# A change to a kernel

A Trainium2 kernel in raw Bass. Each change is traced through the code before it is run; then its result is given, and at the end why.

## The inputs

From the reference program:

~~~python
kernel_name = 'mk_audio_tower_d1_tok_aud1d768_r4_21a514'
~~~

The reference program's inputs, by name, type and shape:

~~~text
x: float32 [64, 4000]
L0_tok_conv_w0: float32 [128, 1, 10]
L0_tok_ln_g0: float32 [128]
L0_tok_ln_b0: float32 [128]
L0_tok_conv_w1: float32 [128, 128, 3]
L0_tok_ln_g1: float32 [128]
L0_tok_ln_b1: float32 [128]
L0_tok_conv_w2: float32 [128, 128, 3]
L0_tok_ln_g2: float32 [128]
L0_tok_ln_b2: float32 [128]
L0_tok_conv_w3: float32 [128, 128, 3]
L0_tok_ln_g3: float32 [128]
L0_tok_ln_b3: float32 [128]
L0_tok_conv_w4: float32 [128, 128, 3]
L0_tok_ln_g4: float32 [128]
L0_tok_ln_b4: float32 [128]
L0_tok_conv_w5: float32 [128, 128, 2]
L0_tok_ln_g5: float32 [128]
L0_tok_ln_b5: float32 [128]
L0_tok_conv_w6: float32 [128, 128, 2]
L0_tok_ln_g6: float32 [128]
L0_tok_ln_b6: float32 [128]
L0_tok_fln_g: float32 [128]
L0_tok_fln_b: float32 [128]
L0_tok_proj_w: float32 [128, 192]
L0_tok_proj_b: float32 [192]
L0_attn_w_qkv: float32 [576, 192]
L0_attn_w_proj: float32 [192, 192]
L0_attn_b_proj: float32 [192]
L0_ffn_router_w: float32 [192, 8]
L0_ffn_w_gate: float32 [8, 192, 192]
L0_ffn_w_up: float32 [8, 192, 192]
L0_ffn_w_down: float32 [8, 192, 192]
L0_ffn_ws_gate: float32 [192, 768]
L0_ffn_ws_up: float32 [192, 768]
L0_ffn_ws_down: float32 [768, 192]
L0_ffn_sg_w: float32 [192, 1]
L0_ffn_sg_b: float32 [1]
~~~

## The kernel

This version passes the check below. Parts that the changes do not touch are left out, as marked.

~~~python
from contextlib import ExitStack
from math import sqrt
import numpy as np
import concourse.bass as bass
from concourse import mybir
ALU = mybir.AluOpType
ACT = mybir.ActivationFunctionType
F32 = mybir.dt.float32
BF16 = mybir.dt.bfloat16
F32R = mybir.dt.float32r
I32 = mybir.dt.int32
U32 = mybir.dt.uint32
AX = mybir.AxisListType
P = 128
BATCH, SAMPLES = 64, 4000
# ... lines 16 to 25 left out
SL = POS0 // SLICES
XROW = SAMPLES + STRIDE0
PARTS = 3
# ... lines 29 to 44 left out
TOK = BATCH * L6.pos
TT = TOK // P
SEQ = L6.pos
D, HEADS, DH = 192, 12, 16
KD = D // 96
LANDMARKS = 64
# ... lines 51 to 56 stand in the diff
    def done(self, ins):
        ins.then_inc(self.sem, 1)
        self.n += 1
    def settle(self):
        self.eng.wait_ge(self.sem, self.base + self.n)
    def at(self, base):
        self.base, self.n = base, 0
def newton_rsqrt(nc, steps, v, y, t, u):
    steps.done(nc.vector.tensor_scalar(y.bitcast(I32), v.bitcast(I32), -0.5, RSQRT_GUESS, ALU.mult, ALU.add))
    for _ in range(3):
        steps.settle()
        steps.done(nc.vector.tensor_tensor(t, v, y, ALU.mult))
        steps.settle()
        steps.done(nc.vector.scalar_tensor_tensor(out=u, in0=t, scalar=-0.5, in1=y, op0=ALU.mult, op1=ALU.mult))
        steps.settle()
        steps.done(nc.vector.scalar_tensor_tensor(out=y, in0=u, scalar=1.5, in1=y, op0=ALU.add, op1=ALU.mult))
    steps.settle()
def round_plan(last):
    order = []
    def conv(l, s, p, *between):
        order.append(("half", l, s, p))
        for step in between:
            step()
        order.append(("conv", l, s, p))
    def step(what, l, s, p=0):
        return lambda: order.append((what, l, s, p))
    var = lambda l, s, p: step("var", l, s, p)
    norm = lambda l, s: step("norm", l, s)
    rows = lambda l, s: step("rows", l, s)
    def scale(l, s, *chunks):
        def add():
# ... lines 88 to 94 left out
    def ahead(*batches):
        def add():
# ... lines 97 to 170 left out
    out, bank, held = [], 0, None
# ... lines 172 to 199 left out
def conv_tower(nc, io, res, top):
    body, per = round_plan(False)
    last, _ = round_plan(True)
    sem = lambda n: top.enter_context(nc.semaphore(n))
# ... lines 204 to 221 left out
    scaled = sem("scaled")
# ... lines 223 to 225 left out
    ident, h6, lnp = res["ident"], res["h6"], res["lnp"]
    with ExitStack() as ctx:
        sb = lambda n, s, d=F32: ctx.enter_context(nc.sbuf_tensor(n, s, d))
        ps = ctx.enter_context(nc.psum_tensor("ps", [P, 8, 512], F32))
        ypair = [ps[:, 0:2, :], ps[:, 2:4, :]]
        spread = [ps[:, 4, :], ps[:, 5, :]]
# ... lines 232 to 251 left out
        pick = sb("pick", [96, 8, P], BF16)
# ... lines 253 to 257 left out
        parts = sb("parts", [P, PARTS, K0, SL], BF16)
# ... lines 259 to 262 left out
        rows = sb("rows", [96, 2, 400], BF16)
        windows_dram = nc.dram_tensor("windows_dram", [ROUNDS, PARTS * K0, ROUND * POS0], BF16, kind="Internal").ap()
        tap = lambda k: phases[:, k % STRIDE0, k // STRIDE0:k // STRIDE0 + SL]
        def chunk(l, slot, c, r):
            L = LAYERS[l]
# ... lines 268 to 279 left out
        def source(l, slot, c, t):
            L = LAYERS[l]
# ... lines 282 to 304 left out
        def joined(l, s, p, r):
            L = LAYERS[l]
# ... lines 307 to 318 left out
        with nc.Block() as block:
# ... lines 320 to 396 left out
            def _(pe):
# ... lines 398 to 416 left out
                def run(plan, r, o):
                    for what, l, s, p, n in plan:
                        L = LAYERS.get(l)
# ... lines 420 to 473 left out
            def _(act):
# ... lines 475 to 483 left out
                def run(plan, r, o):
                    for what, l, s, p, n in plan:
                        L = LAYERS.get(l)
# ... lines 487 to 506 left out
            def _(dve):
# ... lines 508 to 578 left out
                def run(plan, r, o):
                    for what, l, s, p, n in plan:
                        L = LAYERS.get(l)
# ... lines 582 to 588 left out
                        elif what == "norm":
                            k, sl, wide = 4 * L.chunks, s, L.w
                            v, y, t, q, left = (x[0:wide, sl, 0:k] for x in (vs, rs, ts, us, rest))
                            part = lambda a: rparts[0:wide, sl, :, 32 * a:32 * a + L.chunks]
# ... lines 593 to 624 left out
class RowSums:
# ... lines 626 to 638 left out
    def by_term(self, buffers, i):
        batch = next(n for n, rows in enumerate(self.batches) if i in rows)
        places, wide = self.places(self.batches[batch])
        full = buffers[batch][:, 0:self.terms * wide].rearrange("p (k n) -> p k n", k=self.terms)[:, :, places[i]]
# ... lines 643 to 655 left out
class Before:
    def __init__(self, jobs=0, sums=0, reduced=0, copied=0, pooled=0):
        self.jobs, self.sums, self.reduced, self.copied, self.pooled = jobs, sums, reduced, copied, pooled
    def after(self, *jobs, times=1):
        add = lambda f: sum(f(j) for j in jobs)
        return Before(self.jobs + len(jobs) * times, self.sums + add(lambda j: len(j.batches)) * times, self.reduced + add(lambda j: len(j.reduced)) * times,
                      self.copied + add(lambda j: j.copied()) * times, self.pooled + add(lambda j: j.pooled) * times)
def normalise(nc, steps, src, dst, stats, mv, y, t, u):
    for i in range(TT):
        steps.done(nc.vector.bn_stats(stats[:, i, :], src[i]))
    steps.settle()
    for i in range(TT):
        steps.done(nc.vector.bn_aggr(mv[:, i, :], stats[:, i, :]))
    steps.settle()
    steps.done(nc.vector.tensor_scalar(mv[:, :, 1], mv[:, :, 1], EPS, None, ALU.add))
    steps.settle()
    steps.done(nc.vector.tensor_copy(stats[:, :, 0], mv[:, :, 1]))
    steps.settle()
    newton_rsqrt(nc, steps, stats[:, :, 0], y, t, u)
    for i in range(TT):
        steps.done(nc.vector.tensor_scalar(dst[i], src[i], mv[:, i, 0:1], y[:, i:i + 1], ALU.subtract, ALU.mult))
    steps.settle()
def turn(pe, ps, src, ident, done):
    for k in range(KD):
        for t in range(TT):
            mm = pe.transpose(ps[0:96, k, t * P:(t + 1) * P], src[:, t, 96 * k:96 * k + 96], ident[:, :])
    mm.then_inc(done, 1)
def attention(nc, io, res, top):
    sem = lambda n: top.enter_context(nc.semaphore(n))
    a_in = res["attention_in"]
# ... lines 686 to 701 left out
    share_ready = sem("share_ready")
    e_ready = sem("e_ready")
    out_lanes = sem("out_lanes")
    heads_ready = sem("heads_ready")
    R = SEQ + 1
# ... lines 707 to 714 stand in the diff
        y6, t6, u6 = sb("a_y6", [P, TT]), sb("a_t6", [P, TT]), sb("a_u6", [P, TT])
        xhat_t = sb("a_xhat_t", [96, KD, TOK])
        lanes = sb("lanes", [P, SEQ, 3, HL * DH])
        rowt = sb("rowt", [P, 2, HL * R * DH])
        for_pe = sb("for_pe", [P, 3 * HL * R * DH])
        norm6 = for_pe[:, 0:TOK].rearrange("p (t c) -> p t c", t=TT)
        norm6t = for_pe[:, TOK:2 * TOK]
        xhat = for_pe[:, 2 * TOK:2 * TOK + TT * D].rearrange("p (t c) -> p t c", t=TT)
# ... lines 723 to 725 left out
        scores = sb("scores", [P, HL, SEQ, SEQ])
        peak, epad, den, rden = (sb(n, [P, HL, SEQ]) for n in ("peak", "epad", "den", "rden"))
# ... lines 728 to 739 left out
        scoring = RowSums(DH, lambda i: HL * SEQ, [0, 1, 2], [3, 4, 5], [6, 7, 8, 9], [10, 11],
                          lambda i: grid(q_l[:, i, :]).unsqueeze(2).broadcast_to([P, HL, SEQ, DH]),
                          lambda i: k_l.rearrange("p j (h d) -> p h j d", d=DH), lambda i: scores[:, :, i, :])
# ... lines 743 to 760 left out
        lined = lambda x: x[:, :, :, :].rearrange("p h i j -> p (h i j)")
# ... lines 762 to 772 left out
        with nc.Block() as block:
            @block.tensor
            def _(pe):
                for t in range(TT):
                    mm = pe.transpose(pt[:, 0, t * P:(t + 1) * P], h6[:, t * P:(t + 1) * P], ident[:, :])
                mm.then_inc(turned, 1)
                pe.wait_ge(to_pe, 1)
                for t in range(TT):
                    mm = pe.transpose(pt[:, 1, t * P:(t + 1) * P], norm6[:, t, :], ident[:, :])
                mm.then_inc(turned, 1)
                pe.wait_ge(to_pe, 2)
                pe.wait_ge(a_in, 16 * LOADS)
                for t in range(TT):
                    mm = pe.matmul(pt[:, 2 + t // 4, (t % 4 // 2) * 512 + (t % 2) * D:(t % 4 // 2) * 512 + (t % 2) * D + D],
                                   norm6t[:, t * P:(t + 1) * P], proj_w[:, :], start=True, stop=True)
                mm.then_inc(projected, 1)
# ... lines 789 to 791 left out
                for t in range(TT):
                    for n in range(2):
                        if t >= 2:
                            pe.wait_ge(qkv_copied[n], 2 * (t - 1))
                        for k in range(KD):
                            mm = pe.matmul(pt[:, 2 + t % 2, n * 512:n * 512 + 288], xhat_t[:, k, t * P:(t + 1) * P],
                                           qkv_w[:, k, n * 288:(n + 1) * 288], start=(k == 0), stop=(k == KD - 1))
                    mm.then_inc(qkv_ready, 1)
                def sums(job, at):
                    for n, rows in enumerate(job.batches):
# ... lines 802 to 806 left out
                        for k in range(job.terms):
                            mm = pe.matmul(pt[:, n, 0:wide], ident[:, :], sum_buffers[n][:, k * wide:(k + 1) * wide],
                                           start=(k == 0), stop=(k == job.terms - 1))
                        mm.then_inc(pe_summed, 1)
# ... lines 811 to 818 left out
                for i in range(SEQ):
                    at = i % (SEQ // 2) * P
                    mm = pe.transpose(pt[0:96, i // (SEQ // 2), at:at + P], attn[:, i, :], ident[:, :])
                mm.then_inc(turned, 1)
                pe.wait_ge(to_pe, 5)
                pe.wait_ge(heads_ready, 2)
                for t in range(TT):
                    for k in range(KD):
                        mm = pe.matmul(pt[:, 2 + t // 4, (t % 4 // 2) * 512 + (t % 2) * D:(t % 4 // 2) * 512 + (t % 2) * D + D],
                                       xhat_t[:, k, t * P:(t + 1) * P], out_w[:, k, :], start=(k == 0), stop=(k == KD - 1))
                mm.then_inc(projected, 1)
            @block.gpsimd
            def _(pool):
                pool.memset(eye[:, :, :], 0.0).then_inc(eye_ready, 1)
                pool.wait_ge(eye_ready, 1)
                pool.affine_select(out=eye[:, :, :], in_=eye[:, :, :], compare_op=ALU.not_equal, fill=1.0, base=0,
                                   pattern=[[1, R], [-1, R]], channel_multiplier=0).then_inc(eye_ready, 1)
# ... lines 836 to 841 stand in the diff
                        pool.wait_ge(copied, at.copied)
                    for i in job.sum_pe_pool:
                        pool.tensor_tensor(job.by_term(sum_buffers, i), job.first(i), job.second(i),
                                           ALU.mult).then_inc(pool_multiplied, 1)
                    for i in job.by_pool:
                        pool.tensor_tensor(pooled_row(job, i), job.first(i), job.second(i), ALU.mult).then_inc(pool_multiplied, 1)
# ... lines 848 to 856 left out
                    multiply(squaring, at_iteration(n))
                    pool.wait_ge(cubic_ready, n + 1)
                    multiply(closing, at_iteration(n).after(squaring))
                multiply(applying, at_applying)
# ... lines 861 to 866 stand in the diff
                        act.copy(*to_lanes(t, odd, 0)).then_inc(qkv_copied[0], 1)
                def copies(job, at):
                    def mirror(rows):
                        for i in rows:
                            if i in job.mirrors():
                                act.wait_ge(row_done, at.reduced + job.reduced.index(i) + 1)
                                act.copy(*job.mirror(i)).then_inc(copied, 1)
                    def batch(n, rows):
                        act.wait_ge(pe_summed, at.sums + n + 1)
                        for to, src in job.copies(pt[:, n, :], rows):
                            act.copy(to, src).then_inc(copied, 1)
# ... lines 878 to 886 left out
                act.activation(scores[:, :, :, :], scores[:, :, :, :], ACT.Exp, scale=DH ** -0.5).then_inc(exp_done, 1)
                act.activation(epad[:, :, :], peak[:, :, :], ACT.Exp, scale=-(DH ** -0.5)).then_inc(exp_done, 1)
# ... lines 889 to 891 left out
                with act.Fori(0, PINV_ITERS) as n:
                    act.wait_ge(row_done, at_iteration(n).reduced)
                    act.wait_ge(copied, at_iteration(n).copied)
                    act.activation(lined(e34), lined(e1), ACT.Copy, scale=0.75).then_inc(share_ready, 1)
# ... lines 896 to 899 left out
                for half in range(2):
                    act.copy(*heads_turned(0, half)).then_inc(heads_ready, 1)
            @block.vector
            def _(dve):
# ... lines 904 to 908 left out
                nc.vector.tensor_copy(t6[:, :], y6[:, :]).then_inc(to_pe, 1)
                dve.wait_ge(turned, 2)
                nc.vector.tensor_scalar(norm6t[:, :], pt[:, 1, 0:TOK], lnp[:, 14:15], lnp[:, 15:16],
                                        ALU.mult, ALU.add).then_inc(to_pe, 1)
# ... lines 913 to 922 left out
                nc.vector.tensor_copy(t6[:, :], y6[:, :]).then_inc(to_pe, 1)
                dve.wait_ge(turned, 3)
                nc.vector.tensor_copy(xhat_t[:, :, :].rearrange("p k (i b) -> p k b i", i=SEQ),
                                      pt[0:96, 0:2, 0:TOK].rearrange("p k (b i) -> p k b i", i=SEQ)).then_inc(to_pe, 1)
                steps.done(nc.vector.tensor_tensor(hidden[:, :, :], hidden[:, :, :], out_b[:, :].unsqueeze(1)
                                                   .broadcast_to([P, TT, D]), ALU.add))
                def sums(job, at):
# ... lines 930 to 933 left out
                    for m in range(n + 1):
                        if m < n:
# ... lines 936 to 939 left out
                            products = rowt[:, m % 2, 0:job.width(i) * job.terms].rearrange(
# ... lines 941 to 994 left out
                nc.vector.tensor_scalar(norms[:, 1:2], norms[:, 1:2], scale[:, 0:1], PADS / LANDMARKS,
                                        ALU.max, ALU.add).then_inc(peaks, 1)
# ... lines 997 to 1003 left out
                steps.done(nc.vector.tensor_scalar(scale[:, 1:2], scale[:, 1:2], -1.0, None, ALU.mult))
                steps.settle()
                heads = lambda x: x[:, :, :, :].rearrange("p h i j -> p h (i j)")
                nc.vector.scalar_tensor_tensor(
                    out=heads(e1), in0=heads(e2), scalar=scale[:, 1:2],
                    in1=eye[:, :, :].rearrange("p i j -> p (i j)").unsqueeze(1).broadcast_to([P, HL, R * R]),
                    op0=ALU.mult, op1=ALU.add).then_inc(e_ready, 1)
# ... lines 1011 to 1013 left out
                with dve.Fori(0, PINV_ITERS) as n:
# ... lines 1015 to 1017 left out
                    nc.vector.scalar_tensor_tensor(out=lined(c4), in0=lined(e2), scalar=0.25, in1=lined(e34),
                                                   op0=ALU.mult, op1=ALU.add).then_inc(cubic_ready, 1)
# ... lines 1020 to 1024 left out
                nc.vector.tensor_tensor(attn[:, :, :].rearrange("p i (h d) -> p i h d", d=DH),
                                        wv[:, :, 1:R, :].rearrange("p h i d -> p i h d"),
                                        attn[:, :, :].rearrange("p i (h d) -> p i h d", d=DH), ALU.subtract).then_inc(out_lanes, 1)
                dve.wait_ge(turned, 4)
                steps.done(nc.vector.tensor_copy(*heads_turned(1, 0)))
                nc.vector.tensor_copy(*heads_turned(1, 1)).then_inc(to_pe, 1)
                dve.wait_ge(projected, 2)
# ... lines 1032 to 1042 stand in the diff
    iota_ready = sem("iota_ready")
    hi_ready = sem("hi_ready")
    lo_ready = sem("lo_ready")
# ... lines 1046 to 1081 stand in the diff
        wheref = sb("wheref", [P, TT, 8])
# ... lines 1083 to 1147 stand in the diff
                    for g in range(2):
                        act.copy(w_hi[:, m % SPLIT, g, :, :], whole(m, g)).then_inc(hi_ready, 1)
# ... lines 1150 to 1238 stand in the diff
def attention_weights(sp, io, res):
    halves = lambda x: x.rearrange("(k p) n -> p k n", k=KD)
    sp.dma_start(res["proj_w"][:, :], io["proj_w"]).then_inc(res["attention_in"], 16)
    sp.dma_start(res["qkv_w"][:, :, :], halves(io["qkv_w"])).then_inc(res["attention_in"], 16)
    sp.dma_start(res["out_w"][:, :, :], halves(io["out_w"])).then_inc(res["attention_in"], 16)
def expert_weights(nc, io, res, ctx):
# ... lines 1245 to 1264 stand in the diff
        conv_tower(nc, io, res, top)
        expert_weights(nc, io, res, top)
        attention(nc, io, res, top)
        experts(nc, io, res, top)
def kernel(**a):
    import concourse.bacc as bacc
    from concourse.bass_utils import run_bass_kernel_spmd
# ... lines 1272 to 1277 stand in the diff
        "w0": conv[0][:, 0, :],
        "w": np.concatenate([c.transpose(1, 2, 0) for c in conv[1:]], 1),
        "lnp": np.stack([g[n] for pair in names for n in pair], 1),
        "proj_w": g["L0_tok_proj_w"],
        "proj_b": g["L0_tok_proj_b"],
        "qkv_w": g["L0_attn_w_qkv"].T.reshape(D, 3, 2, D // 2).transpose(0, 2, 1, 3).reshape(D, 3 * D),
        "out_w": g["L0_attn_w_proj"].T,
# ... lines 1285 to 1292 stand in the diff
    io, sent = {}, {}
    for name, x in arrays.items():
        x = np.ascontiguousarray(x)
        sent[f"in_{name}"] = x
        io[name] = nc.dram_tensor(f"in_{name}", x.shape, mybir.dt.from_np(x.dtype), kind="ExternalInput").ap()
    io["out"] = nc.dram_tensor("out_tokens", (TOK, D), F32, kind="ExternalOutput").ap()
    audio_tower(nc, io)
    r = run_bass_kernel_spmd(nc, [sent], core_ids=[0])
    return r.results[0]["out_tokens"].reshape(BATCH, SEQ, D)
~~~

## The check

Each version is built for the chip and then run in the instruction-level simulator with its race detector on. The run must end, and the outputs must be finite and agree with the reference within bounds. A version can fail by a data race, a semaphore race, a deadlock, NaN or inf, wrong values, a read of memory that it has not written, or a refusal by the build. The simulator fills memory that was never written with NaN and refuses most reads of bytes that still belong to an earlier tile.

## Change 1, to the kernel above

~~~diff
--- before.py
+++ after.py
@@ -51,6 +51,8 @@
 PADS = LANDMARKS - SEQ
 PINV_ITERS = 6
 EXPERTS, HID, SHID = 8, 192, 768
+PICK_ROWS = 2 * 32 + EXPERTS + 1
+PICK_TILES = EXPERTS * HID // P + 1
 class Steps:
     def __init__(self, eng, sem):
         self.eng, self.sem, self.base, self.n = eng, sem, 0, 0
@@ -707,8 +709,11 @@
     HL = HEADS // 2
     ROOT = sqrt(PADS)
     ident, h6, lnp, hidden = (res[k] for k in ("ident", "h6", "lnp", "hidden"))
+    pick_ready = sem("pick_ready")
+    pick_copied = res["pick_copied"] = sem("pick_copied")
     with ExitStack() as ctx:
         sb = lambda n, s, d=F32: ctx.enter_context(nc.sbuf_tensor(n, s, d))
+        pick_f = sb("pick_f", [EXPERTS + 1, PICK_TILES, P])
         pt = ctx.enter_context(nc.psum_tensor("pt", [P, 4, 1024], F32))
         proj_w, qkv_w, out_w, proj_b, out_b = (res[k] for k in ("proj_w", "qkv_w", "out_w", "proj_b", "out_b"))
         stats, mv = sb("a_stats", [P, TT, 6]), sb("a_mv", [P, TT, 2])
@@ -836,6 +841,15 @@
                 pool.memset(smat[:, :, 0, :], ROOT / LANDMARKS).then_inc(eye_ready, 1)
                 pool.wait_ge(eye_ready, 3)
                 pool.memset(smat[:, :, 0, 0], PADS / LANDMARKS).then_inc(eye_ready, 1)
+                pool.memset(res["expert_pick"][:, :, :], 0.0).then_inc(pick_ready, 1)
+                pool.memset(pick_f[:, :, :], 1.0).then_inc(pick_ready, 1)
+                pool.wait_ge(pick_ready, 2)
+                starts = [[P, PICK_TILES], [1, P]]
+                pool.affine_select(out=pick_f[:, :, :], in_=pick_f[:, :, :], compare_op=ALU.is_ge, fill=0.0, base=0,
+                                   pattern=starts, channel_multiplier=-HID).then_inc(pick_ready, 1)
+                pool.wait_ge(pick_ready, 3)
+                pool.affine_select(out=pick_f[:, :, :], in_=pick_f[:, :, :], compare_op=ALU.is_ge, fill=0.0, base=HID - 1,
+                                   pattern=[[-P, PICK_TILES], [-1, P]], channel_multiplier=HID).then_inc(pick_ready, 1)
                 def multiply(job, at):
                     if at is not at_scoring:
                         pool.wait_ge(row_done, at.reduced)
@@ -861,6 +875,10 @@
             @block.scalar
             def _(act):
                 act.activation(warm[:, :], ident[:, 0:1], ACT.Exp)
+                act.copy(res["ident_b"][:, :], ident[:, :]).then_inc(pick_copied, 1)
+                act.wait_ge(pick_ready, 4)
+                for n in range(3):
+                    act.copy(res["expert_pick"][32 * n:32 * n + EXPERTS + 1, :, :], pick_f[:, :, :]).then_inc(pick_copied, 1)
                 for t in range(TT):
                     act.wait_ge(qkv_ready, t + 1)
                     for odd in range(2):
@@ -1032,11 +1050,15 @@
                 for out, bank in projected_tiles():
                     steps.done(nc.vector.tensor_tensor(out, out, bank, ALU.add))
                 steps.settle()
+X_TILES = ((0, 0), (1, P), (2, D - P))
 def experts(nc, io, res, top):
     sem = lambda n: top.enter_context(nc.semaphore(n))
     f_steps = sem("f_steps")
     f_pe = sem("f_pe")
     f_turned = sem("f_turned")
+    x_high = sem("x_high")
+    x_ready = sem("x_ready")
+    xt_ready = sem("xt_ready")
     routed = sem("routed")
     logits_ready = sem("logits_ready")
     f_exp = sem("f_exp")
@@ -1046,36 +1068,41 @@
     up_ready = sem("up_ready")
     silu_done = sem("silu_done")
     act_ready = sem("act_ready")
-    down_ready = sem("down_ready")
+    mix_parts = sem("mix_parts")
+    mix_turned = sem("mix_turned")
+    mix_copied = sem("mix_copied")
+    spread_ready = sem("spread_ready")
+    scaled = sem("f_scaled")
+    act_hi = sem("act_hi")
+    act_lo = sem("act_lo")
+    down_in = sem("down_in")
+    down_hi = sem("down_hi")
+    down_lo = sem("down_lo")
+    down_done = sem("down_done")
+    cross_done = sem("cross_done")
+    out_ready = sem("out_ready")
+    main_added = sem("main_added")
     summed = sem("summed")
     out_done = sem("out_done")
     N_HID = EXPERTS * HID + SHID
     MT = N_HID // P
     ROUTED_T = EXPERTS * HID // P
-    ident, hidden = res["ident"], res["hidden"]
-    gate_w, up_w, down_w, router_w, gate_b = (res[k] for k in ("gate_w", "up_w", "down_w", "router_w", "gate_b"))
-    def parts_of(unit):
-        if unit == 0:
-            return [(ROUTED_T + i, 0, P) for i in range(SHID // P)]
-        a, b = (unit - 1) * HID, unit * HID
-        out = []
-        while a < b:
-            end = min(b, (a // P + 1) * P)
-            out.append((a // P, a % P, a % P + end - a))
-            a = end
-        return out
+    NE = EXPERTS + 1
+    HALF = TOK // 2
+    REST = D - P
+    ident, ident_b, hidden, pick = (res[k] for k in ("ident", "ident_b", "hidden", "expert_pick"))
+    gate_w, up_w, router_w, gate_b = (res[k] for k in ("gate_w", "up_w", "router_w", "gate_b"))
     with ExitStack() as ctx:
         sb = lambda n, s, d=F32: ctx.enter_context(nc.sbuf_tensor(n, s, d))
         pf = ctx.enter_context(nc.psum_tensor("pf", [P, 4, 1024], F32))
         stats, mv = sb("f_stats", [P, TT, 6]), sb("f_mv", [P, TT, 2])
         y6, t6, u6 = sb("f_y6", [P, TT]), sb("f_t6", [P, TT]), sb("f_u6", [P, TT])
-        xhat = sb("f_xhat", [P, TT, D])
-        xhat_t = sb("f_xhat_t", [96, KD, TOK])
-        x_hi, x_lo = sb("x_hi", [96, KD, TOK], F32R), sb("x_lo", [96, KD, TOK], F32R)
+        x = [sb(f"x_pack{j}", [P, TOK], F32R) for j in range(3)]
         SPLIT = 4
-        w_hi, w_lo = (sb(n, [96, SPLIT, 2, KD, P], F32R) for n in ("w_hi", "w_lo"))
+        w_hi = sb("w_hi", [P, SPLIT, 2, 3, P], F32R)
+        LOWS = 3
+        w_lo = sb("w_lo", [P, LOWS, 2, 2, P], F32R)
         whole = lambda m, g: (gate_w, up_w)[g][:, :, m * P:(m + 1) * P]
-        NE = EXPERTS + 1
         logit, prob = sb("logit", [P, TT, NE]), sb("prob", [P, TT, NE])
         top = sb("top", [P, TT, 8])
         where = sb("where", [P, TT, 8], U32)
@@ -1083,65 +1110,133 @@
         iota_i, iota_f = sb("iota_i", [P, 8], I32), sb("iota_f", [P, 8])
         one, two = sb("one", [P, TT, 8]), sb("two", [P, TT, 8])
         peak, total = sb("f_peak", [P, TT]), sb("f_total", [P, TT])
-        mix = sb("mix", [P, TT, NE])
-        silu = sb("silu", [P, 2, TOK])
+        mix, left = sb("mix", [P, TT, NE]), sb("mix_left", [P, TT, NE])
+        parts = sb("mix_parts_b", [P, TT, PICK_ROWS], BF16)
+        mix_t = sb("mix_t", [PICK_ROWS, TOK], BF16)
+        silu = [sb("silu", [P, TOK]), res["h6"]]
         acts = sb("acts", [P, MT, TOK])
+        HIGH = 3
+        high, low = sb("acts_hi", [P, HIGH, TOK], F32R), sb("acts_lo", [P, HIGH, TOK], F32R)
+        w_both = sb("down_both", [P, MT, 2, D], F32R)
+        w_high, w_low = w_both[:, :, 0, :], w_both[:, :, 1, :]
+        lined = lambda a, b: acts[:, a:b, :].rearrange("p a c -> p (a c)")
+        xhat = lined(0, 2).rearrange("p (t c) -> p t c", t=TT)
+        xt = acts[:, 2:4, :]
+        DOWN_AT = ROUTED_T
+        down_w = lined(DOWN_AT, MT)[:, 0:MT * D].rearrange("p (t c) -> p t c", t=MT)
+        cross = acts[:, 0:2, :].rearrange("p a c -> p (a c)")[:, 0:TT * D].rearrange("p (t c) -> p t c", t=TT)
+        halves = lambda v: v.rearrange("p (n c) -> p n c", n=2)
+        slot = lambda m: 2 * ((m + 1) % 2)
+        gate_out = lambda m: pf[:, slot(m), :]
+        up_out = lambda m: pf[:, slot(m) + 1, :]
+        in_use = lambda v: halves(v)[:, :, 0:HALF]
+        raw = pf[:, 1, 896:896 + TT * NE]
+        spread = pf[:, 2, :]
+        sums_of = lambda t: (pf[:, 3, :], pf[:, 0, :], pf[:, 1, :])[t // 2][:, t % 2 * 512:t % 2 * 512 + 2 * D]
+        full = lambda m: acts[:, m, :]
+        DOWN_FIRST, DOWN_STEPS = 5, 6
+        DOWN_EACH = MT // DOWN_STEPS
+        down_part = lambda n: slice(n * DOWN_EACH, (n + 1) * DOWN_EACH)
         with nc.Block() as block:
             @block.sync
             def _(sp):
+                sp.dma_start(down_w, io["down_w"].rearrange("(t p) n -> p t n", p=P)).then_inc(down_in, 16)
                 for t in range(TT):
-                    sp.wait_ge(summed, TT * EXPERTS + t + 1)
+                    sp.wait_ge(summed, t + 1)
                     sp.dma_start(io["out"][t * P:(t + 1) * P, :], hidden[:, t, :]).then_inc(out_done, 16)
                 sp.wait_ge(out_done, 16 * TT)
             @block.gpsimd
             def _(pool):
                 pool.iota(iota_i[:, :], pattern=[[1, 8]], base=0, channel_multiplier=0).then_inc(iota_ready, 1)
+                pool.memset(parts[:, :, :], 0.0).then_inc(iota_ready, 1)
                 for m in range(MT):
-                    if m >= SPLIT:
-                        pool.wait_ge(up_ready, m - SPLIT + 1)
+                    if m >= LOWS:
+                        pool.wait_ge(up_ready, m - LOWS + 1)
                     for g in range(2):
                         pool.wait_ge(hi_ready, 2 * m + g + 1)
-                        pool.tensor_tensor(w_lo[:, m % SPLIT, g, :, :], whole(m, g), w_hi[:, m % SPLIT, g, :, :].bitcast(F32),
+                        rounded, left_over = w_hi[:, m % SPLIT, g, :, :], w_lo[:, m % LOWS, g, :, :]
+                        pool.tensor_tensor(left_over[:, 0, :], whole(m, g)[:, 0, :], rounded[:, 0, :].bitcast(F32), ALU.subtract)
+                        pool.tensor_tensor(left_over[0:REST, 1, :], whole(m, g)[0:REST, 1, :], rounded[0:REST, 1, :].bitcast(F32),
                                            ALU.subtract).then_inc(lo_ready, 1)
+                    if DOWN_FIRST <= m < DOWN_FIRST + DOWN_STEPS:
+                        tiles = down_part(m - DOWN_FIRST)
+                        pool.wait_ge(down_hi, m - DOWN_FIRST + 1)
+                        pool.tensor_tensor(w_low[:, tiles, :], down_w[:, tiles, :], w_high[:, tiles, :].bitcast(F32),
+                                           ALU.subtract).then_inc(down_lo, 1)
+                for t in range(TT):
+                    pool.wait_ge(cross_done, t + 1)
+                    pool.wait_ge(main_added, t + 1)
+                    pool.tensor_tensor(hidden[:, t, :], hidden[:, t, :], cross[:, t, :], ALU.add).then_inc(summed, 1)
+            def spread_tile(pe, tile):
+                for n in range(2):
+                    mm = pe.matmul(spread[:, n * 512:n * 512 + HALF], pick[:, tile, :], mix_t[:, n * HALF:(n + 1) * HALF],
+                                   start=True, stop=True)
+                mm.then_inc(spread_ready, 1)
             @block.tensor
             def _(pe):
                 pe.wait_ge(f_pe, 1)
-                turn(pe, pf, xhat, ident, f_turned)
-                pe.wait_ge(f_pe, 2)
-                pe.wait_ge(res["f_in"], 16 * res["f_loads"])
-                for t in range(TT):
-                    for k in range(KD):
-                        mm = pe.matmul(pf[:, 2, t * NE:(t + 1) * NE], xhat_t[:, k, t * P:(t + 1) * P], router_w[:, k, :],
-                                       start=(k == 0), stop=(k == KD - 1))
-                mm.then_inc(routed, 1)
-                pe.wait_ge(f_pe, 4)
+                pe.wait_ge(res["pick_copied"], 4)
+                for j, a in reversed(X_TILES):
+                    for t in range(TT):
+                        mm = pe.transpose(pf[:, j, t * P:(t + 1) * P], xhat[:, t, a:a + P], ident[:, :])
+                    mm.then_inc(f_turned, 1)
+                pe.wait_ge(x_high, 2)
+                pe.wait_ge(x_ready, 2)
                 for m in range(MT):
                     if m == 1:
-                        pe.wait_ge(logits_ready, 1)
+                        pe.wait_ge(xt_ready, 2)
+                        for t in range(TT):
+                            tokens = slice(t * P, (t + 1) * P)
+                            pe.matmul(raw[:, t * NE:(t + 1) * NE], xt[:, 0, tokens], router_w[:, 0, :], start=True, stop=False)
+                            mm = pe.matmul(raw[:, t * NE:(t + 1) * NE], xt[0:REST, 1, tokens], router_w[0:REST, 1, :],
+                                           start=False, stop=True)
+                        mm.then_inc(routed, 1)
                     if m >= 2:
                         pe.wait_ge(act_ready, m - 1)
+                    if m == MT - 2:
+                        pe.wait_ge(mix_parts, 3)
+                        for t in range(TT):
+                            mm = pe.matmul(up_out(m)[0:PICK_ROWS, t * P:(t + 1) * P], parts[:, t, :], ident_b[:, :], start=True, stop=True)
+                        mm.then_inc(mix_turned, 1)
                     pe.wait_ge(lo_ready, 2 * (m + 1))
-                    for g in range(2):
-                        hi, lo = w_hi[:, m % SPLIT, g, :, :], w_lo[:, m % SPLIT, g, :, :]
+                    for g, out in enumerate((gate_out(m), up_out(m))):
+                        if g == 1 and m == 1:
+                            pe.wait_ge(logits_ready, 1)
+                        if g == 1 and m == MT - 2:
+                            pe.wait_ge(mix_copied, 1)
+                        hi, lo = w_hi[:, m % SPLIT, g, :, :], w_lo[:, m % LOWS, g, :, :]
+                        products = [(hi[:, 0, :], x[0]), (hi[:, 1, :], x[1]), (hi[:, 2, :], x[2]), (lo[:, 0, :], x[0]),
+                                    (lo[0:REST, 1, :], x[1][0:REST, :])]
                         for n in range(2):
-                            products = [(w, x, k) for w, x in ((hi, x_hi), (hi, x_lo), (lo, x_hi)) for k in range(KD)]
-                            for j, (w, x, k) in enumerate(products):
-                                mm = pe.matmul(pf[:, 2 * (m % 2) + g, n * 512:n * 512 + TOK // 2], w[:, k, :],
-                                               x[:, k, n * TOK // 2:(n + 1) * TOK // 2],
+                            for j, (w, moving) in enumerate(products):
+                                mm = pe.matmul(out[:, n * 512:n * 512 + HALF], w, moving[:, n * HALF:(n + 1) * HALF],
                                                start=(j == 0), stop=(j == len(products) - 1))
+                        if g == 0 and m == MT - 1:
+                            pe.wait_ge(silu_done, MT - 1)
+                            spread_tile(pe, 0)
                     mm.then_inc(up_ready, 1)
-                for unit in range(NE):
-                    for t in range(TT):
-                        n = unit * TT + t
-                        if unit == 0:
-                            pe.wait_ge(act_ready, MT)
-                        if n >= 8:
-                            pe.wait_ge(summed, n - 7)
-                        rows = parts_of(unit)
-                        for j, (tile, a, b) in enumerate(rows):
-                            mm = pe.matmul(pf[:, n % 8 // 2, (n % 2) * 512:(n % 2) * 512 + D], acts[a:b, tile, t * P:(t + 1) * P],
-                                           down_w[a:b, tile, :], start=(j == 0), stop=(j == len(rows) - 1))
-                        mm.then_inc(down_ready, 1)
+                pe.wait_ge(scaled, 1)
+                spread_tile(pe, 1)
+                pe.wait_ge(act_ready, MT)
+                pe.wait_ge(down_lo, DOWN_STEPS)
+                for m in range(MT):
+                    if 2 <= m + 2 <= ROUTED_T:
+                        pe.wait_ge(scaled, m + 2)
+                        spread_tile(pe, m + 2)
+                    pe.wait_ge(act_lo, m + 1)
+                    stationary = lambda v, t: v[:, t * P:(t + 1) * P]
+                    hi, lo = high[:, m % HIGH, :], low[:, m % HIGH, :]
+                    if m < MT - 1:
+                        for t in range(TT):
+                            out = sums_of(t)
+                            pe.matmul(out, stationary(hi, t), w_both[:, m, :, :].rearrange("p a n -> p (a n)"), start=(m == 0), stop=False)
+                            mm = pe.matmul(out[:, 0:D], stationary(lo, t), w_high[:, m, :], start=False, stop=False)
+                        mm.then_inc(down_done, 1)
+                    else:
+                        for t in range(TT):
+                            out = sums_of(t)
+                            pe.matmul(out, stationary(hi, t), w_both[:, m, :, :].rearrange("p a n -> p (a n)"), start=False, stop=False)
+                            pe.matmul(out[:, 0:D], stationary(lo, t), w_high[:, m, :], start=False, stop=True).then_inc(out_ready, 1)
             @block.scalar
             def _(act):
                 def rounded(m):
@@ -1150,89 +1245,132 @@
                 act.wait_ge(res["f_in"], 16 * res["f_loads"])
                 for m in range(SPLIT - 1):
                     rounded(m)
+                act.wait_ge(f_turned, 2)
+                act.copy(x[1][:, :], pf[:, 1, 0:TOK]).then_inc(x_high, 1)
+                act.wait_ge(f_turned, 3)
+                act.copy(x[0][:, :], pf[:, 0, 0:TOK]).then_inc(x_high, 1)
+                act.copy(xt[:, 0, :], pf[:, 0, 0:TOK]).then_inc(xt_ready, 1)
+                act.copy(xt[0:REST, 1, :], pf[0:REST, 1, 0:TOK]).then_inc(xt_ready, 1)
                 act.wait_ge(logits_ready, 1)
                 act.activation(prob[:, :, :], logit[:, :, :], ACT.Exp).then_inc(f_exp, 1)
                 for m in range(MT):
                     act.wait_ge(up_ready, m + 1)
                     if m >= 2:
                         act.wait_ge(act_ready, m - 1)
-                    act.activation(silu[:, m % 2, :].rearrange("p (n c) -> p n c", n=2),
-                                   pf[:, 2 * (m % 2), :].rearrange("p (n c) -> p n c", n=2)[:, :, 0:TOK // 2],
-                                   ACT.Silu).then_inc(silu_done, 1)
+                    act.activation(halves(silu[m % 2][:, :]), in_use(gate_out(m)), ACT.Silu).then_inc(silu_done, 1)
                     if m + SPLIT - 1 < MT:
                         rounded(m + SPLIT - 1)
+                    if DOWN_FIRST <= m < DOWN_FIRST + DOWN_STEPS:
+                        tiles = down_part(m - DOWN_FIRST)
+                        act.wait_ge(down_in, 16)
+                        act.copy(w_high[:, tiles, :], down_w[:, tiles, :]).then_inc(down_hi, 1)
+                for m in range(MT):
+                    act.wait_ge(scaled, m + 1)
+                    if m >= HIGH:
+                        act.wait_ge(down_done, m - HIGH + 1)
+                    act.copy(high[:, m % HIGH, :], full(m)).then_inc(act_hi, 1)
+                for t in range(TT):
+                    act.wait_ge(out_ready, t + 1)
+                    act.copy(cross[:, t, :], sums_of(t)[:, D:2 * D]).then_inc(cross_done, 1)
             @block.vector
             def _(dve):
                 steps = Steps(dve, f_steps)
-                tile = lambda x: [x[:, t, :] for t in range(TT)]
-                normalise(nc, steps, tile(hidden), tile(xhat), stats, mv, y6[:, :], t6[:, :], u6[:, :])
-                nc.vector.tensor_copy(t6[:, :], y6[:, :]).then_inc(f_pe, 1)
+                over = lambda v, n=8: v.unsqueeze(2).broadcast_to([P, TT, n])
+                def gated(m):
+                    dve.wait_ge(silu_done, m + 1)
+                    if m == DOWN_AT:
+                        dve.wait_ge(down_lo, DOWN_STEPS)
+                    nc.vector.tensor_tensor(halves(full(m)), halves(silu[m % 2][:, :]), in_use(up_out(m)), ALU.mult).then_inc(act_ready, 1)
+                def shared_out(m):
+                    dve.wait_ge(act_ready, m + 1)
+                    dve.wait_ge(spread_ready, min(m, ROUTED_T) + 1)
+                    nc.vector.tensor_tensor(halves(full(m)), halves(full(m)), in_use(spread), ALU.mult).then_inc(scaled, 1)
+                def remainder(m):
+                    dve.wait_ge(act_hi, m + 1)
+                    nc.vector.tensor_tensor(low[:, m % HIGH, :], full(m), high[:, m % HIGH, :].bitcast(F32), ALU.subtract).then_inc(act_lo, 1)
+                normalise(nc, steps, [hidden[:, t, :] for t in range(TT)], [xhat[:, t, 0:D] for t in range(TT)], stats, mv,
+                          y6[:, :], t6[:, :], u6[:, :])
+                nc.vector.tensor_copy(xhat[:, :, D:2 * P], xhat[:, :, 0:2 * P - D]).then_inc(f_pe, 1)
                 dve.wait_ge(f_turned, 1)
-                nc.vector.tensor_copy(xhat_t[:, :, :], pf[0:96, 0:2, 0:TOK]).then_inc(f_pe, 1)
-                dve.wait_ge(f_pe, 2)
-                nc.vector.tensor_copy(x_hi[:, :, :], xhat_t[:, :, :]).then_inc(f_pe, 1)
-                dve.wait_ge(f_pe, 3)
-                nc.vector.tensor_tensor(x_lo[:, :, :], xhat_t[:, :, :], x_hi[:, :, :].bitcast(F32), ALU.subtract).then_inc(f_pe, 1)
+                steps.done(nc.vector.tensor_copy(x[2][:, :], pf[:, 2, 0:TOK]))
+                steps.settle()
+                nc.vector.tensor_tensor(x[2][:, :], pf[:, 2, 0:TOK], x[2][:, :].bitcast(F32), ALU.subtract).then_inc(x_ready, 1)
+                dve.wait_ge(x_high, 1)
+                nc.vector.tensor_tensor(x[1][REST:P, :], pf[REST:P, 1, 0:TOK], x[1][REST:P, :].bitcast(F32), ALU.subtract).then_inc(x_ready, 1)
                 dve.wait_ge(res["f_in"], 16 * res["f_loads"])
                 dve.wait_ge(routed, 1)
-                raw = pf[:, 2, 0:TT * NE].rearrange("p (t e) -> p t e", t=TT)
-                over = lambda x, n=8: x.unsqueeze(2).broadcast_to([P, TT, n])
-                steps.done(nc.vector.tensor_reduce(peak[:, :], raw[:, :, 0:EXPERTS], AX.X, ALU.max))
-                steps.settle()
-                steps.done(nc.vector.tensor_tensor(logit[:, :, 0:EXPERTS], raw[:, :, 0:EXPERTS], over(peak[:, :]), ALU.subtract))
-                nc.vector.tensor_scalar(logit[:, :, EXPERTS], raw[:, :, EXPERTS], gate_b[:, 0:1], -1.0, ALU.add, ALU.mult)\
+                scores = raw.rearrange("p (t e) -> p t e", t=TT)
+                steps.done(nc.vector.tensor_reduce(peak[:, :], scores[:, :, 0:EXPERTS], AX.X, ALU.max))
+                steps.settle()
+                steps.done(nc.vector.tensor_tensor(logit[:, :, 0:EXPERTS], scores[:, :, 0:EXPERTS], over(peak[:, :]), ALU.subtract))
+                nc.vector.tensor_scalar(logit[:, :, EXPERTS], scores[:, :, EXPERTS], gate_b[:, 0:1], -1.0, ALU.add, ALU.mult)\
                     .then_inc(logits_ready, 1)
+                gated(0)
                 dve.wait_ge(f_exp, 1)
                 steps.done(nc.vector.tensor_reduce(total[:, :], prob[:, :, 0:EXPERTS], AX.X, ALU.add))
                 steps.done(nc.vector.tensor_scalar(peak[:, :], prob[:, :, EXPERTS], 1.0, None, ALU.add))
                 steps.settle()
                 steps.done(nc.vector.reciprocal(total[:, :], total[:, :]))
-                steps.done(nc.vector.reciprocal(mix[:, :, 0], peak[:, :]))
+                steps.done(nc.vector.reciprocal(mix[:, :, EXPERTS], peak[:, :]))
                 steps.settle()
                 steps.done(nc.vector.tensor_tensor(prob[:, :, 0:EXPERTS], prob[:, :, 0:EXPERTS], over(total[:, :]), ALU.mult))
                 steps.settle()
                 for t in range(TT):
                     steps.done(nc.vector.max(top[:, t, :], prob[:, t, 0:EXPERTS]))
                 steps.settle()
+                gated(1)
                 for t in range(TT):
                     steps.done(nc.vector.max_index(where[:, t, :], top[:, t, :], prob[:, t, 0:EXPERTS]))
                 steps.done(nc.vector.tensor_tensor(total[:, :], top[:, :, 0], top[:, :, 1], ALU.add))
-                dve.wait_ge(iota_ready, 1)
+                dve.wait_ge(iota_ready, 2)
                 steps.done(nc.vector.tensor_copy(iota_f[:, :], iota_i[:, :]))
                 steps.settle()
                 steps.done(nc.vector.tensor_copy(wheref[:, :, :], where[:, :, :]))
                 steps.done(nc.vector.reciprocal(peak[:, :], total[:, :]))
                 steps.settle()
+                gated(2)
                 steps.done(nc.vector.tensor_tensor(top[:, :, :], top[:, :, :], over(peak[:, :]), ALU.mult))
                 each = iota_f[:, :].unsqueeze(1).broadcast_to([P, TT, 8])
                 steps.done(nc.vector.tensor_tensor(one[:, :, :], each, over(wheref[:, :, 0]), ALU.is_equal))
                 steps.done(nc.vector.tensor_tensor(two[:, :, :], each, over(wheref[:, :, 1]), ALU.is_equal))
-                steps.done(nc.vector.tensor_scalar(total[:, :], mix[:, :, 0], -1.0, 1.0, ALU.mult, ALU.add))
+                steps.done(nc.vector.tensor_scalar(total[:, :], mix[:, :, EXPERTS], -1.0, 1.0, ALU.mult, ALU.add))
                 steps.settle()
                 steps.done(nc.vector.tensor_tensor(one[:, :, :], one[:, :, :], over(top[:, :, 0]), ALU.mult))
                 steps.done(nc.vector.tensor_tensor(two[:, :, :], two[:, :, :], over(top[:, :, 1]), ALU.mult))
                 steps.settle()
                 steps.done(nc.vector.tensor_tensor(one[:, :, :], one[:, :, :], two[:, :, :], ALU.add))
                 steps.settle()
-                steps.done(nc.vector.tensor_tensor(mix[:, :, 1:NE], one[:, :, :], over(total[:, :]), ALU.mult))
-                for m in range(MT):
-                    dve.wait_ge(silu_done, m + 1)
-                    two_halves = lambda x: x.rearrange("p (n c) -> p n c", n=2)
-                    nc.vector.tensor_tensor(two_halves(acts[:, m, :]), two_halves(silu[:, m % 2, :]),
-                                            two_halves(pf[:, 2 * (m % 2) + 1, :])[:, :, 0:TOK // 2], ALU.mult).then_inc(act_ready, 1)
-                steps.settle()
-                for unit in range(NE):
-                    for t in range(TT):
-                        n = unit * TT + t
-                        dve.wait_ge(down_ready, n + 1)
-                        if unit:
-                            dve.wait_ge(summed, n - TT + 1)
-                        nc.vector.scalar_tensor_tensor(out=hidden[:, t, :], in0=pf[:, n % 8 // 2, (n % 2) * 512:(n % 2) * 512 + D],
-                                                       scalar=mix[:, t, unit:unit + 1], in1=hidden[:, t, :],
-                                                       op0=ALU.mult, op1=ALU.add).then_inc(summed, 1)
+                steps.done(nc.vector.tensor_tensor(mix[:, :, 0:EXPERTS], one[:, :, :], over(total[:, :]), ALU.mult))
+                steps.settle()
+                gated(3)
+                value = mix
+                for n in range(3):
+                    part = parts[:, :, 32 * n:32 * n + NE]
+                    nc.vector.tensor_copy(part, value[:, :, :]).then_inc(mix_parts, 1)
+                    if n < 2:
+                        dve.wait_ge(mix_parts, n + 1)
+                        steps.done(nc.vector.tensor_tensor(left[:, :, :], value[:, :, :], part, ALU.subtract))
+                        steps.settle()
+                        value = left
+                for m in range(4, MT - 3):
+                    gated(m)
+                dve.wait_ge(mix_turned, 1)
+                nc.vector.tensor_copy(mix_t[:, :], up_out(MT - 2)[0:PICK_ROWS, 0:TOK]).then_inc(mix_copied, 1)
+                gated(MT - 3)
+                gated(MT - 2)
+                shared_out(0)
+                gated(MT - 1)
+                remainder(0)
+                for m in range(1, MT):
+                    shared_out(m)
+                    remainder(m)
+                for t in range(TT):
+                    dve.wait_ge(out_ready, t + 1)
+                    nc.vector.tensor_tensor(hidden[:, t, :], hidden[:, t, :], sums_of(t)[:, 0:D], ALU.add).then_inc(main_added, 1)
 def shared_tensors(nc, ctx):
     sb = lambda n, s, d=F32: ctx.enter_context(nc.sbuf_tensor(n, s, d))
-    return {"ident": sb("ident", [P, P]), "h6": sb("h6", [P, TOK]), "lnp": sb("lnp", [P, 16]),
+    return {"ident": sb("ident", [P, P]), "ident_b": sb("ident_b", [P, P], BF16),
+            "expert_pick": sb("expert_pick", [PICK_ROWS, PICK_TILES, P], BF16), "h6": sb("h6", [P, TOK]), "lnp": sb("lnp", [P, 16]),
             "proj_w": sb("proj_w", [CH, D]), "qkv_w": sb("qkv_w", [96, KD, 3 * D]),
             "out_w": sb("out_w", [96, KD, D]),
             "attention_in": ctx.enter_context(nc.semaphore("attention_in"))}
@@ -1245,20 +1383,19 @@
     sb = lambda n, s, d=F32: ctx.enter_context(nc.sbuf_tensor(n, s, d))
     N = EXPERTS * HID + SHID
     res.update(hidden=sb("hidden", [P, TT, D]), proj_b=sb("proj_b", [P, D]), out_b=sb("out_b", [P, D]),
-               gate_w=sb("gate_w", [96, KD, N]), up_w=sb("up_w", [96, KD, N]), down_w=sb("down_w", [P, N // P, D]),
-               router_w=sb("router_w", [96, KD, EXPERTS + 1]), gate_b=sb("gate_b", [P, 1]),
+               gate_w=sb("gate_w", [P, 3, N]), up_w=sb("up_w", [P, 3, N]),
+               router_w=sb("router_w", [P, 2, EXPERTS + 1]), gate_b=sb("gate_b", [P, 1]),
                f_in=ctx.enter_context(nc.semaphore("experts_in")), f_loads=5)
     with nc.Block() as block:
         @block.sync
         def _(sp):
-            halves = lambda x: x.rearrange("(k p) n -> p k n", k=KD)
             for bias in ("proj_b", "out_b"):
                 sp.dma_start(res[bias][:, :], io[bias].partition_broadcast(P)).then_inc(res["attention_in"], 16)
-            sp.dma_start(res["gate_w"][:, :, :], halves(io["gate_w"])).then_inc(res["f_in"], 16)
-            sp.dma_start(res["up_w"][:, :, :], halves(io["up_w"])).then_inc(res["f_in"], 16)
-            sp.dma_start(res["router_w"][:, :, :], halves(io["router_w"])).then_inc(res["f_in"], 16)
+            sp.dma_start(res["gate_w"][:, :, :], io["gate_w"]).then_inc(res["f_in"], 16)
+            sp.dma_start(res["up_w"][:, :, :], io["up_w"]).then_inc(res["f_in"], 16)
+            sp.dma_start(res["router_w"][:, 0, :], io["router_w"][0:P, :]).then_inc(res["f_in"], 16)
+            sp.dma_start(res["router_w"][0:D - P, 1, :], io["router_w"][P:D, :]).then_inc(res["f_in"], 16)
             sp.dma_start(res["gate_b"][:, :], io["gate_b"].partition_broadcast(P)).then_inc(res["f_in"], 16)
-            sp.dma_start(res["down_w"][:, :, :], io["down_w"].rearrange("(t p) n -> p t n", p=P)).then_inc(res["f_in"], 16)
 def audio_tower(nc, io):
     with ExitStack() as top:
         res = shared_tensors(nc, top)
@@ -1272,6 +1409,7 @@
     g = {k: np.asarray(v) for k, v in a.items()}
     conv = [g[f"L0_tok_conv_w{i}"] for i in range(7)]
     names = [(f"L0_tok_ln_g{i}", f"L0_tok_ln_b{i}") for i in range(7)] + [("L0_tok_fln_g", "L0_tok_fln_b")]
+    packed = lambda x: np.stack([np.concatenate([x, x], 0)[a:a + P] for _, a in X_TILES], 1)
     by_hidden = lambda x: x.transpose(1, 0, 2).reshape(D, EXPERTS * HID)
     arrays = {
         "x": np.pad(g["x"], ((0, 0), (0, STRIDE0))),
@@ -1285,8 +1423,8 @@
         "out_b": g["L0_attn_b_proj"],
         "router_w": np.concatenate([g["L0_ffn_router_w"], g["L0_ffn_sg_w"]], 1),
         "gate_b": g["L0_ffn_sg_b"],
-        "gate_w": np.concatenate([by_hidden(g["L0_ffn_w_gate"]), g["L0_ffn_ws_gate"]], 1),
-        "up_w": np.concatenate([by_hidden(g["L0_ffn_w_up"]), g["L0_ffn_ws_up"]], 1),
+        "gate_w": packed(np.concatenate([by_hidden(g["L0_ffn_w_gate"]), g["L0_ffn_ws_gate"]], 1)),
+        "up_w": packed(np.concatenate([by_hidden(g["L0_ffn_w_up"]), g["L0_ffn_ws_up"]], 1)),
         "down_w": np.concatenate([g["L0_ffn_w_down"].reshape(EXPERTS * HID, D), g["L0_ffn_ws_down"]], 0),
     }
     nc = bacc.Bacc("TRN2", target_bir_lowering=False, num_devices=1)
~~~

### Trace

1. Hunks in order.
- Constants: `PICK_ROWS` = 73, `PICK_TILES` = 13.
- `attention`: semaphores `pick_ready`, `pick_copied`; SBUF `pick_f` [9,13,128]. Pool builds `pick_f` and zeroes `expert_pick`; ACT fills `ident_b` and rows 0, 32, 64 onward of `expert_pick`.
- `experts`: new semaphores; `x[0..2]`, `w_hi` [P,4,2,3,P], `w_lo` with 3 slots, `parts`, `mix_t`, `high`, `low`, `w_both`. `xhat`, `xt`, `down_w`, `cross` alias `acts`; `silu[1]` is `h6`. PSUM views `raw`, `spread`, `sums_of`.
- SP loads `down_w`; Pool splits weights and adds `cross`.
- PE: three transposes, five-product gate/up, spreads, a down loop over `sums_of`.
- ACT and DVE: copies, `gated`, `shared_out`, `remainder`, final evacuation.
- `shared_tensors`, `expert_weights`, host packing: `gate_w`/`up_w` become [P,3,N].

2. Sizes. `y6` is [P,TT] and `raw` spans TT·9 columns from 896; TOK = 64·SEQ, and the 12 score rows of `RowSums` give SEQ = 12, TOK = 768, TT = 6. N_HID = 2304, MT = 18, ROUTED_T = 12, HALF = 384, REST = 64, DOWN_EACH = 3. Each `pf[:, j, :]` is 1024 fp32, banks 2j and 2j+1.

3. SBUF in `experts`, per partition: `gate_w`+`up_w` 55,296 B, `acts` 55,296, `w_both` 27,648, `high`+`low` 18,432, `w_hi` 12,288, `x` 9,216, `w_lo` 6,144, and about 30 KiB of shared and small tensors. That is near 208 KiB. Sum in bytes of the rest: `hidden` 4,608, biases 1,536, `ident` 512, `ident_b` 256, `expert_pick` 3,328, `h6` 3,072, `lnp` 64, `proj_w` 768, `qkv_w` 4,608, `out_w` 1,536, `silu` 3,072, `mix_t` 1,536, `parts` 876, small tensors about 2,300: 28,072. Total about 212,400 B against about 212,800. It fits narrowly before padding. The total in `attention` cannot be formed, since its allocations are left out; there the growth is +18,432 +6,656 +3,584 −13,824.

4. Pick. The first select keeps 128·tile + j − 192·e ≥ 0, the second 191 − 128·tile − j + 192·e ≥ 0. Row e owns hidden 192e..192e+191; row 8 owns 1536..1727, covering tile 12 whole. `pick_ready` 2, 3, 4 order the Pool steps and the ACT copies; PE waits `pick_copied` ≥ 4, one plus three increments. Closed.

5. Input split. `xhat` is 1536/6 = 256 columns: 0:192 normalised, 192:256 a copy of 0:64. `x[1]` holds features 128..191 (high) and, after the subtract, the low of 0..63; `x[2]` the low of 64..191. Host tiles at offsets 0, 128, 64 match. `w_hi[..., 2, :]` is written by `rounded`, which copies all three tiles. DVE reads `pf[:,2]` after `f_turned` 1. DVE reads `pf[REST:P,1]` after `x_high` 1, while ACT's later copy reads `pf[0:64,1]`: other quadrants, and both are reads.

6. m = 0: `slot` = 2, banks 4–7, after `x_ready` 2, which covers the DVE reads of `pf[:,2]`. m = 1: slot 0; `xt_ready` 2 covers the ACT reads of `pf[:,0]` and `pf[:,1]`. `raw` sits in bank 3, columns 896..950; the up matmuls wait `logits_ready`, raised on the last DVE reader of `raw`. Whether the `steps.done` read just before it is covered rests on DVE queue order; the Trainium skill (PSUM — Partial Sum Buffer) calls that queue strict FIFO. Router reads of `router_w` follow `f_in` through ACT's wait and `xt_ready`.

7. `acts` aliases. `gated(0)`, `gated(1)` overwrite `xhat`, after `silu_done`, after `up_ready`, after the transposes. `gated(2)` and `gated(3)` overwrite `xt` after `routed`. `down_w` needs 3456 of 4608 columns; `gated(12)` waits `down_lo` 6, raised after m = 10 on Pool, which needs only `up_ready` 8 and `down_hi` 6. No cycle.

8. Mix turn at m = 16: slot 2, `up_out` = `pf[:,3]`, last read by `gated(14)`; PE waits `act_ready` 15. DVE runs `gated` up to 14, then waits `mix_turned`. Outputs of 128 columns stay within a bank. Spread 0 at m = 17 writes `pf[:,2]` after `silu_done` 17. DVE then waits `act_ready` 1, `spread_ready` 1. Each later spread m+2 waits `scaled` m+2, the reader of spread m+1; `act_lo` m+1 does not depend on it. Thirteen spreads in all, matching min(m,12)+1. `low` slot reuse is ordered through `act_hi` and `down_done`. Live.

9. Down accumulation. `sums_of(t)`: t = 0,1 banks 6,7; t = 2,3 banks 0,1; t = 4,5 banks 2,3. One group a bank, 384 columns, `start` only at m = 0. `act_ready` 18 covers the earlier readers. The lo product adds onto columns 0:192 whose bits are set. Values agree.

10. Final evacuation: do two engines share a bank? ACT: `act.wait_ge(out_ready, t + 1)` then `act.copy(cross[:, t, :], sums_of(t)[:, D:2 * D])`. DVE: `dve.wait_ge(out_ready, t + 1)` then a read of `sums_of(t)[:, 0:D]`. For t = 0 both read bank 6, all four quadrants, columns 192:384 and 0:192. Both are released by the same increment; DVE does not wait `cross_done`, ACT does not wait `main_added`. The Trainium skill (PSUM — Partial Sum Buffer) states that a ScalarE read and a VectorE read on one bank and quadrant collide even on disjoint columns, with wrong data. Nothing orders them, for every t from 0 to 5. This is a bank conflict.

11. An earlier candidate: ACT's `act.copy(xt[:, 0, :], pf[:, 0, 0:TOK])` against PE. PE waits `x_high` 2 and writes only banks 4–7 until `xt_ready`; closed. `silu` reads `gate_out` while `gated` reads `up_out`: different banks. On DVE the second `left` subtract follows the `mix_parts` wait. `cross` overwrites `acts[0:2]` long after `act_lo`. The Pool pair writing `left_over` touches disjoint bytes.

12. Weighing. Counts, aliases and values close. The SBUF total is tight but computes as fitting, so a refusal is possible but not shown. The unordered ACT and DVE reads of each `sums_of(t)` bank stand on every schedule. The forecast is failure by a PSUM bank conflict.

Verdict before the run: it fails with a data race (chance of passing: 35 in 100).

### Result

The version failed with a data race.

~~~text
PsumBankConflict: PSUM bank conflict (core 0): Activation READ(pf) and the earlier DVE READ(pf) both use PSUM bank 6, partitions 0-31, and nothing orders them: the earlier instruction is DVE instruction #1459 and engine Activation is only synchronized with DVE instructions through #1458.
Prior Instruction I-6430 : DVE TensorTensor wait:S[out_ready]>=1 out=[dt.float32@hidden_set:[[1152, 128], [1, 192]]] in=[dt.float32@hidden_set:[[1152, 128], [1, 192]], dt.float32@pf_set+3072:[[4096, 128], [1, 192]]] op=AluOpType.add  update:S[main_added]++1
Current Instruction I-6179 : ACT TensorCopy wait:S[out_ready]>=1 out=[dt.float32@acts_set:[[13824, 128], [1, 192]]] in=[dt.float32@pf_set+3264:[[4096, 128], [1, 192]]]  update:S[cross_done]++1
~~~

## Trying a fix

Step 10 found this fault. The message's bank 6 is `sums_of(0)`: DVE instruction #1459 reads columns 0:192 (`pf_set+3072`) and the Activation copy reads from `pf_set+3264`, both on `out_ready` alone. The repair tried here orders the pair for every t; Pool already needs both results.

~~~diff
--- before.py
+++ after.py
@@ -1272,4 +1272,5 @@
                 for t in range(TT):
                     act.wait_ge(out_ready, t + 1)
+                    act.wait_ge(main_added, t + 1)
                     act.copy(cross[:, t, :], sums_of(t)[:, D:2 * D]).then_inc(cross_done, 1)
             @block.vector
~~~

`main_added` reaches t + 1 only when the DVE add of tile t has finished, so the two reads of each bank no longer meet, while DVE has moved on to another bank. DVE waits for nothing from ACT there, so no cycle arises, and no count or space changes. What remains is a second fault behind the first, such as wrong values or the read of columns 192:384, which the final `stop=True` matmul does not cover. Chance of passing: 83 in 100.

The patched version passed the check.

The run confirms that the added wait removes the conflict, with every count and value closing; the patched version was not run on a chip. The patch cures the fault. It gives up the overlap of ACT's copy with DVE's add of the same tile. Pool's `pool.wait_ge(main_added, t + 1)` now adds nothing, since `cross_done` comes after that add. The printed code shows no other place to mend.

## Why change 1 failed

The rule comes from the Trainium skill (PSUM — Partial Sum Buffer): two engines on one bank and 32-partition quadrant collide, reads against reads included, on disjoint columns too. In the kernel before the change, DVE was the only reader of these banks in the final loop. On a chip the overlap would raise `PSUM_COLLISION` and could return wrong sums (not run).

The trace in hindsight. The forecast was right, and step 10 decided it. Two details of the trace are off, and neither bears on the fault. Step 6 gives `raw` as columns 896..950, but 6·9 = 54 columns from 896 end at 949. Step 7's "needs only" leaves out Pool's wait for `hi_ready` 22, which ACT raises before `down_hi` 6. Step 2 took SEQ = 12 from the `RowSums` batches, since `L6` is left out; the message's row steps 1152 = 6·192 and 13824 = 18·768 confirm it. Step 3 estimated the small tensors and left the `attention` total open; the version reached the simulator, so the space doubt is settled. Step 5's "both are reads" is no protection; the different quadrants close it. The patched version keeps those lines and passed.

To carry over. When a change lets two of TensorE, ScalarE and VectorE access PSUM with nothing ordering them, as when an evacuation is split between ScalarE and VectorE, work out the bank and quadrants of each access. Where both are shared, check that one access is ordered after the completion of the other, directly or through another engine; different banks or different quadrants need no such order. A shared wait on the matmul's semaphore and disjoint columns do not keep them apart.
